# Rescheduling of the weight-mean, batch-norm-constant, padding and shortcut work around the end of the attention layers

A Trainium2 kernel in raw Bass, reviewed for correctness before it was run.

## The reference

~~~python
import numpy as np
import jax
import jax.numpy as jnp
def _softmax(x, axis=-1):
    return jax.nn.softmax(x, axis=axis)
def _gelu(x):
    return jax.nn.gelu(x, approximate=True)
def _silu(x):
    return jax.nn.silu(x)
def _sigmoid(x):
    return jax.nn.sigmoid(x)
def _layernorm(x, axis=-1, eps=1e-05):
    m = jnp.mean(x, axis=axis, keepdims=True)
    v = jnp.var(x, axis=axis, keepdims=True)
    return (x - m) / jnp.sqrt(v + eps)
def _scatter_add(tgt, idx, src, axis=0):
    return tgt.at[idx].add(src)
def _segment_sum(src, seg, n):
    return jax.ops.segment_sum(src, seg, n)
kernel_name = 'mk_conv_seq_d4_conv_nchw256_r4_f172ab'
def setup_inputs(seed: int=0):
    np.random.seed(seed)
    _w = jnp.asarray
    def _rec_inputs():
        import jax
        import jax.numpy as jnp
        _gk = jax.random.key(seed)
        x = 7.22e-05 + 1 * jax.random.normal(jax.random.fold_in(_gk, 1), (8, 64, 16, 16), jnp.float32)
        return x
    x = _rec_inputs()
    def _L0_conv_setup():
        import jax, jax.numpy as jnp
        import numpy as np
        key = jax.random.key(seed)
        ks = jax.random.split(key, 6)
        B, C, W, H = (8, 64, 16, 16)
        Cq, Cv = (C // 8, C // 2)
        x = jax.random.normal(ks[0], (B, C, W, H), dtype=jnp.float32)
        Wq = jax.random.normal(ks[1], (Cq, C), dtype=jnp.float32) / np.sqrt(C)
        Wk = jax.random.normal(ks[2], (Cq, C), dtype=jnp.float32) / np.sqrt(C)
        Wv = jax.random.normal(ks[3], (Cv, C), dtype=jnp.float32) / np.sqrt(C)
        Wo = jax.random.normal(ks[4], (C, Cv), dtype=jnp.float32) / np.sqrt(Cv)
        gamma = jax.random.normal(ks[5], (1,), dtype=jnp.float32) * 0.1
        return {'x': x, 'Wq': Wq, 'bq': jnp.zeros((Cq,), jnp.float32), 'Wk': Wk, 'bk': jnp.zeros((Cq,), jnp.float32), 'Wv': Wv, 'bv': jnp.zeros((Cv,), jnp.float32), 'Wo': Wo, 'bo': jnp.zeros((C,), jnp.float32), 'gamma': gamma}
    _L0_conv_all = _L0_conv_setup()
    _L0_conv_in = {k: v for k, v in _L0_conv_all.items() if k in ('Wq', 'bq', 'Wk', 'bk', 'Wv', 'bv', 'Wo', 'bo', 'gamma')}
    del _L0_conv_all
    def _L1_conv_setup():
        import jax, jax.numpy as jnp
        import numpy as np
        TEMPERATURE = 1.0
        key = jax.random.key(seed)
        ks = jax.random.split(key, 7)
        B, C, H, W = (4, 64, 16, 16)
        Cqk = C // 8
        s = 0.02
        return {'x': jax.random.normal(ks[0], (B, C, H, W), dtype=jnp.float32), 'Wq': jax.random.normal(ks[1], (Cqk, C), dtype=jnp.float32) * s, 'bq': jax.random.normal(ks[2], (Cqk,), dtype=jnp.float32) * s, 'Wk': jax.random.normal(ks[3], (Cqk, C), dtype=jnp.float32) * s, 'bk': jax.random.normal(ks[4], (Cqk,), dtype=jnp.float32) * s, 'Wv': jax.random.normal(ks[5], (C, C), dtype=jnp.float32) * s, 'bv': jax.random.normal(ks[6], (C,), dtype=jnp.float32) * s}
    _L1_conv_all = _L1_conv_setup()
    _L1_conv_in = {k: v for k, v in _L1_conv_all.items() if k in ('Wq', 'bq', 'Wk', 'bk', 'Wv', 'bv')}
    del _L1_conv_all
    def _L2_conv_setup():
        import jax, jax.numpy as jnp
        import numpy as np
        EPS = 1e-05
        def batch_norm(x, gamma, beta):
            mean = jnp.mean(x, axis=(0, 2, 3), keepdims=True)
            var = jnp.mean((x - mean) ** 2, axis=(0, 2, 3), keepdims=True)
            xhat = (x - mean) * jax.lax.rsqrt(var + EPS)
            return xhat * gamma[None, :, None, None] + beta[None, :, None, None]
        def quantize_w1bit(w):
            E = jax.lax.stop_gradient(jnp.mean(jnp.abs(w)))
            wq = E * jnp.sign(w)
            return w + jax.lax.stop_gradient(wq - w)
        def conv3x3(x, w):
            return jax.lax.conv_general_dilated(x, w, window_strides=(1, 1), padding=((1, 1), (1, 1)), dimension_numbers=('NCHW', 'OIHW', 'NCHW'))
        key = jax.random.key(seed)
        ks = jax.random.split(key, 3)
        B, Cin, Cout, H, W = (32, 64, 64, 56, 56)
        return {'x': jax.random.normal(ks[0], (B, Cin, H, W), jnp.float32), 'gamma0': jnp.ones((Cin,), jnp.float32), 'beta0': jnp.zeros((Cin,), jnp.float32), 'w0': jax.random.normal(ks[1], (Cout, Cin, 3, 3), jnp.float32) * 0.05, 'gamma1': jnp.ones((Cout,), jnp.float32), 'beta1': jnp.zeros((Cout,), jnp.float32), 'w1': jax.random.normal(ks[2], (Cout, Cout, 3, 3), jnp.float32) * 0.05}
    _L2_conv_all = _L2_conv_setup()
    _L2_conv_in = {k: v for k, v in _L2_conv_all.items() if k in ('gamma0', 'beta0', 'w0', 'gamma1', 'beta1', 'w1')}
    del _L2_conv_all
    def _L3_conv_setup():
        import jax, jax.numpy as jnp
        import numpy as np
        EPS = 1e-05
        key = jax.random.key(seed)
        k1, k2, k3 = jax.random.split(key, 3)
        B, C, H, W = (32, 64, 56, 56)
        Cq = C // 4
        x = jax.random.normal(k1, (B, C, H, W), jnp.float32)
        weight = jnp.eye(4, dtype=jnp.float32)[:, :, None] + 0.1 * jax.random.normal(k2, (4, 4, Cq), jnp.float32)
        bias = 0.1 * jax.random.normal(k3, (4, Cq), jnp.float32)
        return {'x': x, 'weight': weight, 'bias': bias}
    _L3_conv_all = _L3_conv_setup()
    _L3_conv_in = {k: v for k, v in _L3_conv_all.items() if k in ('weight', 'bias')}
    del _L3_conv_all
    return {'x': x, 'L0_conv_Wq': _L0_conv_in['Wq'], 'L0_conv_bq': _L0_conv_in['bq'], 'L0_conv_Wk': _L0_conv_in['Wk'], 'L0_conv_bk': _L0_conv_in['bk'], 'L0_conv_Wv': _L0_conv_in['Wv'], 'L0_conv_bv': _L0_conv_in['bv'], 'L0_conv_Wo': _L0_conv_in['Wo'], 'L0_conv_bo': _L0_conv_in['bo'], 'L0_conv_gamma': _L0_conv_in['gamma'], 'L1_conv_Wq': _L1_conv_in['Wq'], 'L1_conv_bq': _L1_conv_in['bq'], 'L1_conv_Wk': _L1_conv_in['Wk'], 'L1_conv_bk': _L1_conv_in['bk'], 'L1_conv_Wv': _L1_conv_in['Wv'], 'L1_conv_bv': _L1_conv_in['bv'], 'L2_conv_gamma0': _L2_conv_in['gamma0'], 'L2_conv_beta0': _L2_conv_in['beta0'], 'L2_conv_w0': _L2_conv_in['w0'], 'L2_conv_gamma1': _L2_conv_in['gamma1'], 'L2_conv_beta1': _L2_conv_in['beta1'], 'L2_conv_w1': _L2_conv_in['w1'], 'L3_conv_weight': _L3_conv_in['weight'], 'L3_conv_bias': _L3_conv_in['bias']}
def reference(x, L0_conv_Wq, L0_conv_bq, L0_conv_Wk, L0_conv_bk, L0_conv_Wv, L0_conv_bv, L0_conv_Wo, L0_conv_bo, L0_conv_gamma, L1_conv_Wq, L1_conv_bq, L1_conv_Wk, L1_conv_bk, L1_conv_Wv, L1_conv_bv, L2_conv_gamma0, L2_conv_beta0, L2_conv_w0, L2_conv_gamma1, L2_conv_beta1, L2_conv_w1, L3_conv_weight, L3_conv_bias):
    import jax
    import jax.numpy as jnp
    def _L0_conv_ref(x, Wq, bq, Wk, bk, Wv, bv, Wo, bo, gamma):
        import jax, jax.numpy as jnp
        import numpy as np
        B, C, W, H = x.shape
        N = W * H
        xf = x.reshape(B, C, N)
        q = jnp.einsum('oc,bcn->bno', Wq, xf) + bq
        k = jnp.einsum('oc,bcn->bon', Wk, xf) + bk[:, None]
        v = jnp.einsum('oc,bcn->bon', Wv, xf) + bv[:, None]
        energy = jnp.einsum('bno,bom->bnm', q, k)
        attn = jax.nn.softmax(energy, axis=-1)
        out = jnp.einsum('bcj,bij->bci', v, attn)
        out = jnp.einsum('oc,bcn->bon', Wo, out) + bo[:, None]
        out = out.reshape(B, C, W, H)
        return gamma * out + x
    def _L1_conv_ref(x, Wq, bq, Wk, bk, Wv, bv):
        import jax, jax.numpy as jnp
        import numpy as np
        TEMPERATURE = 1.0
        B, C, H, W = x.shape
        N = H * W
        xf = x.reshape(B, C, N)
        q = jnp.einsum('oc,bcn->bno', Wq, xf) + bq
        k = jnp.einsum('oc,bcn->bon', Wk, xf) + bk[:, None]
        attn = jax.nn.softmax(jnp.einsum('bno,bom->bnm', q, k), axis=-1)
        v = jnp.einsum('oc,bcn->bon', Wv, xf) + bv[:, None]
        out = jnp.einsum('bcn,bmn->bcm', v, attn).reshape(B, C, H, W)
        return x + out * TEMPERATURE
    def _L2_conv_ref(x, gamma0, beta0, w0, gamma1, beta1, w1):
        import jax, jax.numpy as jnp
        import numpy as np
        EPS = 1e-05
        def batch_norm(x, gamma, beta):
            mean = jnp.mean(x, axis=(0, 2, 3), keepdims=True)
            var = jnp.mean((x - mean) ** 2, axis=(0, 2, 3), keepdims=True)
            xhat = (x - mean) * jax.lax.rsqrt(var + EPS)
            return xhat * gamma[None, :, None, None] + beta[None, :, None, None]
        def quantize_w1bit(w):
            E = jax.lax.stop_gradient(jnp.mean(jnp.abs(w)))
            wq = E * jnp.sign(w)
            return w + jax.lax.stop_gradient(wq - w)
        def conv3x3(x, w):
            return jax.lax.conv_general_dilated(x, w, window_strides=(1, 1), padding=((1, 1), (1, 1)), dimension_numbers=('NCHW', 'OIHW', 'NCHW'))
        out = jax.nn.relu(batch_norm(x, gamma0, beta0))
        shortcut = x
        out = conv3x3(out, quantize_w1bit(w0))
        out = jax.nn.relu(batch_norm(out, gamma1, beta1))
        out = conv3x3(out, quantize_w1bit(w1))
        return out + shortcut
    def _L3_conv_ref(x, weight, bias):
        import jax, jax.numpy as jnp
        import numpy as np
        EPS = 1e-05
        B, C, H, W = x.shape
        Cq = C // 4
        N = B * H * W
        xq = jnp.transpose(x.reshape(B, 4, Cq, H, W), (1, 0, 2, 3, 4))
        mean = xq.mean(axis=(1, 3, 4))
        xc = xq - mean[:, None, :, None, None]
        perm = jnp.transpose(xc, (2, 0, 1, 3, 4)).reshape(Cq, 4, N)
        cov = jnp.einsum('cqn,cpn->cqp', perm, perm) / N
        A = cov + EPS * jnp.eye(4, dtype=x.dtype)
        L = jnp.linalg.cholesky(A)
        U = jnp.swapaxes(L, -1, -2)
        z = jax.scipy.linalg.solve_triangular(U, perm, lower=False)
        z = jnp.transpose(z.reshape(Cq, 4, B, H, W), (1, 2, 0, 3, 4))
        out = jnp.einsum('pqc,qbchw->pbchw', weight, z) + bias[:, None, :, None, None]
        return jnp.transpose(out, (1, 0, 2, 3, 4)).reshape(B, C, H, W)
    def _gn(v, G=32, eps=1e-05):
        B_, C_, H_, W_ = v.shape
        g = v.reshape(B_, G, C_ // G, H_, W_)
        m = jnp.mean(g, axis=(2, 3, 4), keepdims=True)
        s = jnp.var(g, axis=(2, 3, 4), keepdims=True)
        return ((g - m) / jnp.sqrt(s + eps)).reshape(v.shape)
    def _ln_c(v, eps=1e-06):
        m = jnp.mean(v, axis=1, keepdims=True)
        s = jnp.var(v, axis=1, keepdims=True)
        return (v - m) / jnp.sqrt(s + eps)
    def _ln_t(v, eps=1e-05):
        m = jnp.mean(v, axis=-1, keepdims=True)
        s = jnp.var(v, axis=-1, keepdims=True)
        return (v - m) / jnp.sqrt(s + eps)
    def _to_tokens(v):
        B_, C_, H_, W_ = v.shape
        return v.reshape(B_, C_, H_ * W_).transpose(0, 2, 1)
    def _from_tokens(t, like):
        B_, C_, H_, W_ = like.shape
        return t.transpose(0, 2, 1).reshape(B_, C_, H_, W_)
    x = _L0_conv_ref(x, L0_conv_Wq, L0_conv_bq, L0_conv_Wk, L0_conv_bk, L0_conv_Wv, L0_conv_bv, L0_conv_Wo, L0_conv_bo, L0_conv_gamma)
    x = _L1_conv_ref(x, L1_conv_Wq, L1_conv_bq, L1_conv_Wk, L1_conv_bk, L1_conv_Wv, L1_conv_bv)
    x = _L2_conv_ref(x, L2_conv_gamma0, L2_conv_beta0, L2_conv_w0, L2_conv_gamma1, L2_conv_beta1, L2_conv_w1)
    x = _L3_conv_ref(x, L3_conv_weight, L3_conv_bias)
    return x
_drawn_inputs = setup_inputs
def setup_inputs(seed=0):
    import zlib
    import numpy as np
    out = dict(_drawn_inputs(seed))
    spreads = {'L0_conv_bq': (0.0, 0.8),
     'L0_conv_bk': (0.0, 0.8),
     'L0_conv_bv': (0.0, 0.8),
     'L0_conv_bo': (0.0, 0.8),
     'L2_conv_gamma0': (1.0, 0.2),
     'L2_conv_beta0': (0.0, 0.1),
     'L2_conv_gamma1': (1.0, 0.2),
     'L2_conv_beta1': (0.0, 0.1)}
    factors = {'L1_conv_Wq': 8.0,
     'L1_conv_bq': 8.0,
     'L1_conv_Wk': 8.0,
     'L1_conv_bk': 8.0,
     'L1_conv_Wv': 4.996,
     'L1_conv_bv': 8.0}
    for name, (base, spread) in spreads.items():
        noise = np.random.default_rng([zlib.crc32(name.encode()), seed]).standard_normal(out[name].shape)
        drawn = base * np.exp(spread * noise) if base else spread * noise
        out[name] = jnp.asarray(drawn.astype(out[name].dtype))
    for name, factor in factors.items():
        out[name] = (out[name] * factor).astype(out[name].dtype)
    return out
~~~

## The kernel before

This version passed the check below.

Parts that the change does not touch are left out, as marked.

~~~python
from contextlib import ExitStack
import concourse.bass as bass
import numpy as np
from concourse import mybir
F32 = mybir.dt.float32
F16 = mybir.dt.float16
BF16 = mybir.dt.bfloat16
U32 = mybir.dt.uint32
ALU = mybir.AluOpType
ACT = mybir.ActivationFunctionType
AX = mybir.AxisListType
P = 128
B, C, H, W = 8, 64, 16, 16
G = 2
PAIRS = B // G
N = H * W
CH = N // P
FREE = PAIRS * N
LAYERS = 2
ITERS = LAYERS * PAIRS
CQ = C // 8
CV = C // 2
PARTS = ((0, 0), (0, 1), (1, 0), (1, 1), (0, 2), (2, 0), (1, 2), (2, 1))
SPLIT = 3
BLOCK = 32
PART_ROWS = (0, 64, 96)
MAX_ROW, LN_ROW = 0, 32
TAPS = 9
WP = W + 2
HALF = 512
Q = 4
CJ = C // Q
NTOT = B * N
BN_EPS = 1e-5
M2 = 2
WARM = (4, 13, 2, 9, 3, 15)
WARM_START = 6
E_SQUARE_MIN = 1e-37
FP16_ROOM = 128.0
(P_BQK0, P_BQK1, P_GAMMA, P_BO, P_BV0, P_BV1, P_BNG0, P_BNB0, P_BNG1, P_BNB1,
 P_BIAS3, P_BK_FIRST) = range(12)
P_W3 = 12
P_COLS = P_W3 + Q * Q
K_ID = 0
K_MH = K_ID + P
K_FIRST = K_MH + 1
K_AVG = K_FIRST
K_DIF = K_AVG + P
K_REP = K_DIF + P
K_ONES = K_REP + P
K_MASKJ = K_ONES + P
K_HOT = K_MASKJ + C
K_EXPO = K_HOT + Q
K_EPSN = K_EXPO + Q
K_OWN = K_EPSN + Q * Q
K_COLS = K_OWN + G * P
A_P0, A_V0, A_O0, A_P1, A_V1 = (P * n for n in range(5))
A_COLS = 5 * P
# ... lines 59 to 88 left out
def build(nc, x, attn_w, params, consts, select, conv_w, out):
    with ExitStack() as ctx:
        def sb(name, shape, dt=F32):
            return ctx.enter_context(nc.sbuf_tensor(name, shape, dt))
        def sem(name):
            return ctx.enter_context(nc.semaphore(name))
# ... lines 95 to 129 left out
        act32 = sb("act32", [P, FREE])
        base = sb("base", [P, N])
        conv_in = [[sb(f"conv_in{n}{g}", [P, PAIRS, H + 2, WP], F16) for g in range(G)] for n in range(2)]
        xc = sb("xc", [P, FREE])
# ... lines 134 to 147 left out
        hot01 = [sb(f"hot01{n}", [P, Q]) for n in range(2)]
        tt = sb("tt", [P, Q, 2 * Q])
        upd = sb("upd", [P, Q, 2 * Q])
        inv = sb("inv", [P, Q - 1])
# ... lines 152 to 155 left out
        res = sb("res", [P, PAIRS, N])
        banks = [ctx.enter_context(nc.psum_tensor(f"bank{n}", [P, HALF], F32)) for n in range(8)]
        pb_rep, pb_v, pb_pv = banks[0], banks[1], banks[3]
        pb_rows = pb_v[:, N:2 * N]
        pb_s, pb_t = [banks[n] for n in (2, 4, 5)], banks[6:8]
        pb_conv = [[banks[n] for n in ns] for ns in ((0, 1, 4, 5), (6, 7, 2, 0))]
        pb_small = banks[3]
        pb_e = banks[5]
        pb_yt = banks[4:6]
        pb_gram = banks[1]
        pb_out = pb_conv[1]
        pb_warm = banks[6]
        pb_mean = banks[4]
        R_COL = 64
        pb_taps = banks[2][:, N:N + C]
        pb_pivot = banks[1][:, N:N + 1]
        pb_bias = banks[4]
        pb_means = banks[2]
        x_in = [sem(f"x_in{n}") for n in range(PAIRS)]
        p0_in, vo0_in, aw1_in = sem("p0_in"), sem("vo0_in"), sem("aw1_in")
        prm_in, id_in, half_in, kst_in = sem("prm_in"), sem("id_in"), sem("half_in"), sem("kst_in")
        cw_in = [sem(f"cw_in{n}") for n in range(2)]
        pads_set = sem("pads_set")
        wv0_mm, wv0_set, const0_set = sem("wv0_mm"), sem("wv0_set"), sem("const0_set")
        gbo_set = sem("gbo_set")
# ... lines 181 to 185 left out
        s_mm, max_out = sem("s_mm"), sem("max_out")
        total_out, ln_out, shift_out = sem("total_out"), sem("ln_out"), sem("shift_out")
        max1_out, max2_out, ln1_out = sem("max1_out"), sem("max2_out"), sem("ln1_out")
        rows_mm, rows_out = sem("rows_mm"), sem("rows_out")
        shift_set, ones16_set = sem("shift_set"), sem("ones16_set")
        pow2_out = sem("pow2_out")
        t_mm, exp_out = sem("t_mm"), sem("exp_out")
        pv_mm, x_out = sem("pv_mm"), sem("x_out")
        dve_step, w3_set = sem("dve_step"), sem("w3_set")
        sign_out, taps_out = sem("sign_out"), sem("taps_out")
        wabs_out, e_mm = sem("wabs_out"), sem("e_mm")
# ... lines 197 to 207 left out
        conv_mm, stats_out, z0_out = sem("conv_mm"), sem("stats_out"), sem("z0_out")
        base_out, last_stats, x_last = sem("base_out"), sem("last_stats"), sem("x_last")
        yc_out, pre_out, xc_out = sem("yc_out"), sem("pre_out"), sem("xc_out")
        yt_mm, yt_out = sem("yt_mm"), sem("yt_out")
# ... lines 212 to 220 left out
        block = ctx.enter_context(nc.Block())
        def x_of(i):
            lay, b = divmod(i, PAIRS)
            return xs[lay][:, b * N:(b + 1) * N]
        def wait_x(eng, i):
            if i < PAIRS:
                eng.wait_ge(x_in[i], 16)
            else:
                eng.wait_ge(x_out, i - PAIRS + 1)
        def mixed(i):
            return pb_pv[:, 0:N] if i < ITERS - 1 else pb_rep[:, 0:N]
# ... lines 232 to 251 left out
        def _(sp):
            sp.dma_start(xs[0][:, quarter(0)], x[:, quarter(0)]).then_inc(x_in[0], 16)
            sp.dma_start(prm[:], params).then_inc(prm_in, 16)
            sp.dma_start(half[:], select).then_inc(half_in, 16)
            for b in range(2, PAIRS):
# ... lines 257 to 265 left out
                sp.dma_start(out[:, 2 * k * N:2 * (k + 1) * N].rearrange("p (a n) -> p a n", a=2),
                             res[:, 2 * k:2 * (k + 1)]).then_inc(stored, 16)
            sp.wait_ge(stored, 16 * 2)
        @block.gpsimd
        def _(pool):
            zeroed = [t[:].rearrange("p b r w -> p (b r w)").bitcast(U32) for t in conv_in[0] + conv_in[1]]
            nc.gpsimd.memset(shift[:], 0.0).then_inc(shift_set, 1)
            nc.gpsimd.memset(ones16[:], 1.0).then_inc(ones16_set, 1)
            pool.wait_ge(ones16_set, 1)
            for g in range(G):
                nc.gpsimd.memset(ones16[g * C + LN_ROW:(g + 1) * C], -1.0).then_inc(ones16_set, 1)
                pool.wait_ge(ones16_set, 2 + g)
            nc.gpsimd.memset(zeroed[0], 0).then_inc(pads_set, 1)
            def later_parts(i):
                pool.wait_ge(part0_out, i + 1)
                if i >= 2:
                    pool.wait_ge(part2_out, i - 1)
                some = cut[PART_ROWS[1]:P, i]
                nc.gpsimd.tensor_tensor(some, some, tops(some), ALU.subtract).then_inc(part1_out, 1)
                pool.wait_ge(part1_out, i)
                some = cut[PART_ROWS[2]:P, i]
                nc.gpsimd.tensor_tensor(some, some, tops(some), ALU.subtract).then_inc(part2_out, 1)
            def max_parts(i):
                pool.wait_ge(max_out, 2 * i + 2)
                if i >= 2:
                    pool.wait_ge(rows_mm, i - 1)
                nc.gpsimd.tensor_tensor(shifts_of(i, MAX_ROW + 1), shifts_of(i, MAX_ROW), shift_tops(i, MAX_ROW),
                                        ALU.subtract).then_inc(max1_out, 1)
                pool.wait_ge(max1_out, i + 1)
                nc.gpsimd.tensor_tensor(shifts_of(i, MAX_ROW + 2), shifts_of(i, MAX_ROW + 1),
                                        shift_tops(i, MAX_ROW + 1), ALU.subtract).then_inc(max2_out, 1)
            def ln_parts(i):
                pool.wait_ge(ln_out, i + 1)
                if i >= 2:
                    pool.wait_ge(rows_mm, i - 1)
                nc.gpsimd.tensor_tensor(shifts_of(i, LN_ROW + 1), shifts_of(i, LN_ROW), shift_tops(i, LN_ROW),
                                        ALU.subtract).then_inc(ln1_out, 1)
                pool.wait_ge(ln1_out, i + 1)
                nc.gpsimd.tensor_tensor(shifts_of(i, LN_ROW + 2), shifts_of(i, LN_ROW + 1),
                                        shift_tops(i, LN_ROW + 1), ALU.subtract).then_inc(shift_out, 1)
            pool.wait_ge(pads_set, 1)
            later_parts(1)
            pool.wait_ge(part2_out, 1)
            max_parts(0)
            ln_parts(0)
            pool.wait_ge(shift_out, 1)
            later_parts(2)
            pool.wait_ge(part2_out, 2)
            max_parts(1)
            ln_parts(1)
            pool.wait_ge(shift_out, 2)
            later_parts(3)
            pool.wait_ge(part2_out, 3)
            max_parts(2)
            for i in range(1, ITERS - 1):
                if i == ITERS - 2:
                    pool.wait_ge(prm_in, 16)
                    pool.wait_ge(x_out, PAIRS)
                    nc.gpsimd.tensor_scalar(base[:], x_of(ITERS - 1), prm[:, P_BV1:P_BV1 + 1], 1.0,
                                            ALU.add, ALU.mult).then_inc(base_out, 1)
                    pool.wait_ge(base_out, 1)
                ln_parts(i + 1)
                pool.wait_ge(shift_out, i + 2)
                if PAIRS <= i + 3 < ITERS:
                    later_parts(i + 3)
                    pool.wait_ge(part2_out, i + 3)
                if i + 2 < ITERS:
                    max_parts(i + 2)
                if i < len(zeroed):
                    pool.wait_ge(max2_out, i + 3)
                    nc.gpsimd.memset(zeroed[i], 0).then_inc(pads_set, 1)
                    pool.wait_ge(pads_set, i + 1)
            pool.wait_ge(id_in, 16)
            mh = kst[:, K_MH:K_MH + 1]
            for n in range(2):
                pool.wait_ge(sign_out, n + 1)
                pool.wait_ge(pow2_out, n + 1)
                nc.gpsimd.tensor_scalar(taps[n][:], sign[n][:], bn_t[n][:, 2:3], 1.0,
                                        ALU.mult, ALU.mult).then_inc(taps_out, 1)
            for n in range(2):
                pool.wait_ge(var_out, n + 1)
                if n == 1:
                    pool.wait_ge(lo1_out, PAIRS - 1)
                nc.gpsimd.tensor_tensor(rstd[n][:], mv[n][:, 1:2], mh, ALU.pow).then_inc(rstd_out, 1)
                pool.wait_ge(rstd_out, n + 1)
                pool.wait_ge(z0_out, n + 1)
                nc.gpsimd.tensor_tensor(bn_s[n][:], bn_t[n][:, 4:5], rstd[n][:], ALU.mult).then_inc(scale_out, 1)
                pool.wait_ge(scale_out, n + 1)
                nc.gpsimd.tensor_tensor(bn_b[n][:], mv[n][:, 0:1], bn_s[n][:], ALU.mult).then_inc(shift_part, 1)
                pool.wait_ge(shift_part, n + 1)
                nc.gpsimd.tensor_tensor(bn_b[n][:], bn_t[n][:, 5:6], bn_b[n][:], ALU.subtract).then_inc(shift0_set, 1)
                pool.wait_ge(shift0_set, n + 1)
                for q in range(1, PAIRS):
# ... lines 359 to 361 left out
                    else:
                        pool.wait_ge(hi1_out, n * (PAIRS - 2) + q - 1)
                    nc.gpsimd.tensor_tensor(padded(conv_in[n][1], lanes(0), q), img(act32[lanes(1), quarter(q)]),
                                            padded(conv_in[n][1], lanes(1), q), ALU.subtract).then_inc(lo1_out, 1)
            pool.wait_ge(lo1_out, 2 * (PAIRS - 1))
            expo = [kst[:, K_EXPO + q:K_EXPO + q + 1] for q in range(Q)]
            pivot = tt[:].rearrange("p i r -> p (i r)")[:, ::2 * Q + 1]
            pool.wait_ge(pivot_out, 1)
            nc.gpsimd.tensor_tensor(root[:], pivot[:, 0:2], kst[:, K_EXPO:K_EXPO + 2], ALU.pow).then_inc(root_out, 1)
            pool.wait_ge(root_out, 1)
            pool.wait_ge(pivot_out, 2)
            nc.gpsimd.tensor_tensor(root2[:], pivot[:, 2:3], expo[2], ALU.pow).then_inc(root2_out, 1)
            pool.wait_ge(root2_out, 1)
            pool.wait_ge(pivot_out, 3)
            nc.gpsimd.tensor_tensor(piv[:], pivot[:, 3:4], expo[3], ALU.pow).then_inc(piv_out, 1)
        @block.scalar
        def _(act):
# ... lines 379 to 381 left out
            nc.scalar.preload_act_table_set("natural_log_exp_and_others")
            act.wait_ge(prm_in, 16)
            def value_weights():
                nc.scalar.activation(gbo[:], prm[:, P_BO:P_BO + 1], ACT.Identity,
                                     scale=prm[:, P_GAMMA:P_GAMMA + 1]).then_inc(gbo_set, 1)
                act.wait_ge(wv0_mm, 1)
                nc.scalar.activation(wv0[:], pb_e[:, 0:P], ACT.Identity,
                                     scale=prm[:, P_GAMMA:P_GAMMA + 1]).then_inc(wv0_set, 1)
                act.wait_ge(gbo_set, 1)
                nc.scalar.activation(const0[:], pb_e[:, P:P + 1], ACT.Identity, scale=prm[:, P_GAMMA:P_GAMMA + 1],
                                     bias=gbo[:]).then_inc(const0_set, 1)
            def totals(i, g):
                act.wait_ge(max_out, 2 * i + g + 1)
                for t in range(CH):
                    n = g * CH + t
                    part = pb_s[(2 * i + g) % 3][:, t * N:(t + 1) * N]
                    nc.scalar.activation(part, part, ACT.Exp,
                                         bias=shift[:, i % 2, t, g * C + MAX_ROW:g * C + MAX_ROW + 1],
                                         accum_out=total[:, i % 2, n:n + 1]).then_inc(total_out, 1)
                if g == 1:
                    act.wait_ge(total_out, 4 * i + 4)
                    if i >= 2:
                        act.wait_ge(rows_mm, i - 1)
# ... lines 405 to 419 left out
            nc.scalar.activation(first[:, 1], pb_rep[0:G * BLOCK, 0:N], ACT.Identity,
                                 bias=prm[0:G * BLOCK, P_BK_FIRST:P_BK_FIRST + 1]).then_inc(first_k_out, 1)
            value_weights()
            totals(0, 0)
# ... lines 424 to 442 left out
            for n in range(2):
# ... lines 444 to 448 left out
                act.wait_ge(z0_out, n + 1)
                act.wait_ge(pads_set, 4)
                beta = bn_t[n][:, 5:6]
                rows = lanes(0)
# ... lines 453 to 498 left out
            for k in range(0, PAIRS, 2):
                act.wait_ge(fin_mm, k + 1)
                nc.scalar.activation(res[:, k], pb_out[k][:, 0:N], ACT.Identity,
                                     bias=prm[:, P_BIAS3:P_BIAS3 + 1]).then_inc(res_act, 1)
        @block.tensor
        def _(pe):
            mm = nc.tensor.matmul
            ident = kst[:, K_ID:K_ID + P]
            def value_weights():
                pe.wait_ge(vo0_in, 16)
                pe.wait_ge(prm_in, 16)
                mm(pb_e[:, 0:P], aw[0:C, A_V0:A_V0 + P], aw[0:C, A_O0:A_O0 + P], start=True, stop=True)
                mm(pb_e[:, P:P + 1], aw[0:C, A_O0:A_O0 + P], prm[0:C, P_BV0:P_BV0 + 1],
                   start=True, stop=True).then_inc(wv0_mm, 1)
            one = nc.const_aps.tensor(1.0, (P, 1), BF16)
            filler, filled = one.to_broadcast([P, P]), one.to_broadcast([P, HALF])
            def keep_warm(count, bank=pb_warm):
                for _ in range(count):
                    mm(bank[:], filler, filled, start=True, stop=True)
            def project(i):
# ... lines 519 to 523 left out
                w = A_P0 if i < PAIRS else A_P1
                mm(proj(i), aw[:, w:w + P], x_of(i), start=True, stop=True).then_inc(proj_mm, 1)
            def project_first():
                wait_x(pe, 0)
                pe.wait_ge(p0_in, 16)
                for n, (bank, done) in enumerate(((proj(0), proj_mm), (pb_rep[:, 0:N], first_k_mm))):
                    cols = n * G * CQ
                    mm(bank[0:G * BLOCK], aw[:, A_P0 + cols:A_P0 + cols + G * BLOCK], x_of(0), start=True, stop=True).then_inc(done, 1)
            def replicate(i):
                pe.wait_ge(part2_out, i)
# ... lines 534 to 560 left out
            def scores(i):
# ... lines 562 to 566 left out
                for g in range(G):
                    unit = 2 * i + g
                    if unit >= 3:
                        pe.wait_ge(total_out, CH * (unit - 2))
                    if unit == 2:
                        pe.wait_ge(const0_set, 1)
# ... lines 573 to 590 left out
            def add_shifts(i):
# ... lines 592 to 594 left out
                for g in range(G):
                    rows = slice(C * g, C * (g + 1))
                    mm(pb_t[g][:].rearrange("p (t n) -> p t n", t=CH), ones16[rows, :],
                       shift_t[rows, i % 2, :].unsqueeze(1).to_broadcast([C, CH, N]),
                       start=False, stop=True, skip_group_check=True).then_inc(t_mm, 1)
            def shifts_to_rows(i):
                pe.wait_ge(max2_out, i + 1)
                pe.wait_ge(shift_out, i + 1)
                pe.wait_ge(v_out, i + 1)
                tops = shift[:, i % 2].bitcast(BF16)
                for u in range(CH):
                    last = mm(pb_rows[:, u * P:(u + 1) * P], tops[:, u, 1::2], half[:, 0, :], start=True, stop=True)
                last.then_inc(rows_mm, 1)
            def mix(i):
                pe.wait_ge(v_out, i + 1)
                if i < ITERS - 1:
                    pe.wait_ge(part0_out, min(max(i + 4, PAIRS), ITERS))
                    if i >= 1:
                        pe.wait_ge(x_out, i)
                for g in range(G):
                    pe.wait_ge(exp_out, 2 * i + g + 1)
                    for t in range(CH):
                        last = mm(mixed(i)[g * C:(g + 1) * C], vt[:, i % 2, t, g * C:(g + 1) * C],
                                  probs[:, i % 2, g, t, :], start=(t == 0 and i < ITERS - 1), stop=(t == CH - 1),
                                  skip_group_check=(i == ITERS - 1))
                last.then_inc(pv_mm, 1)
            def last_shortcut():
                pe.wait_ge(base_out, 1)
                pe.wait_ge(id_in, 16)
                mm(mixed(ITERS - 1), ident, base[:], start=True, stop=False, skip_group_check=True)
            def weight_means():
                pe.wait_ge(kst_in, 16)
                pe.wait_ge(wabs_out, 2)
                pe.wait_ge(total_out, 2 * CH * (ITERS - 1))
                for n in range(2):
                    last = mm(pb_mean[:, n:n + 1], kst[:, K_ONES:K_ONES + P], wabs[n][:],
                              start=True, stop=True)
                last.then_inc(e_mm, 1)
            keep_warm(WARM_START, pb_t[0])
            project_first()
            project(1)
            scores(0)
            value_weights()
            project(2)
            replicate(1)
            values(0)
            scores(1)
            scores_t(0)
            shifts_to_rows(0)
            project(3)
            add_shifts(0)
            replicate(2)
            values(1)
            for i in range(ITERS):
                if PAIRS <= i + 3 < ITERS:
                    project(i + 3)
                if i + 2 < ITERS:
                    scores(i + 2)
                if i == ITERS - 2:
                    last_shortcut()
                    weight_means()
                if i + 1 < ITERS:
                    shifts_to_rows(i + 1)
                if i == ITERS - 2:
                    scores_t(ITERS - 1)
                    add_shifts(ITERS - 1)
                mix(i)
                if i + 2 < ITERS:
                    values(i + 2)
                if i + 3 < ITERS:
                    replicate(i + 3)
                if i + 1 < ITERS - 1:
                    scores_t(i + 1)
# ... lines 668 to 693 left out
            def transposed(q):
# ... lines 695 to 697 left out
                for k in range(2):
                    col = (2 * q + k) * P
                    last = nc.tensor.transpose(pb_yt[q % 2][:, k * P:(k + 1) * P], yc[:, col:col + P], ident)
                last.then_inc(yt_mm, 1)
            def gram(q):
                pe.wait_ge(yt_out, q + 1)
                for k in range(2 * q, 2 * q + 2):
                    for g in range(G):
                        last = mm(pb_gram[lanes(g), 0:C], yt[:, k, g, 0:C], yt[:, k, g, :],
                                  start=(k == 0), stop=(k == FREE // P - 1), skip_group_check=True)
                if q == PAIRS - 1:
                    last.then_inc(gram_mm, 1)
            pe.wait_ge(x_out, ITERS - 1)
            pe.wait_ge(stats0_out, PAIRS - 1)
            combine(0, range(PAIRS - 1))
            pe.wait_ge(last_stats, 1)
            combine(0, range(PAIRS - 1, PAIRS))
            keep_warm(WARM[1])
            pe.wait_ge(taps_out, 1)
            pe.wait_ge(x_last, 1)
            for q in range(PAIRS):
                conv(0, q)
            pe.wait_ge(eps1_set, 1)
            pe.wait_ge(stats_out, PAIRS - 1)
            combine(1, range(PAIRS - 1))
            pe.wait_ge(stats_out, PAIRS)
            combine(1, range(PAIRS - 1, PAIRS))
            pe.wait_ge(taps_out, 2)
            for k in range(TAPS):
                last = mm(pb_taps, half[:, 0, :], taps[1][:, k, :], start=(k == 0), stop=(k == TAPS - 1))
            last.then_inc(tap_mm, 1)
            keep_warm(WARM[3])
            pe.wait_ge(z0_out, 2)
            mm(pb_small[:, R_COL:R_COL + Q * Q], kst[:, K_REP:K_REP + P], kst[:, K_EPSN:K_EPSN + Q * Q],
# ... lines 732 to 750 left out
            gram(3)
            keep_warm(WARM[4])
            pe.wait_ge(sum_out, 1)
            mm(pb_means[:, 0:Q], kst[:, K_REP:K_REP + P], sum_q[:], start=True, stop=True).then_inc(means_mm, 1)
            mm(pb_bias[:, 0:1], kst[:, K_AVG:K_AVG + P], sum_all[:], start=True, stop=True).then_inc(sum_mm, 1)
            pe.wait_ge(cov_out, 1)
            mm(pb_small[:, R_COL:R_COL + Q * Q], kst[:, K_REP:K_REP + P],
               cov_q[:].rearrange("p i r -> p (i r)"), start=False, stop=True,
               skip_group_check=True).then_inc(cov_mm, 1)
            keep_warm(WARM[5])
            pe.wait_ge(fw_out, 1)
            weights = final_w[:].rearrange("p q j -> p (q j)")
# ... lines 763 to 770 left out
        def _(dve):
            ve = nc.vector
            steps = [0]
            def step(ins):
                ins.then_inc(dve_step, 1)
                steps[0] += 1
                dve.wait_ge(dve_step, steps[0])
            dve.wait_ge(prm_in, 16)
            def power_of_two(n):
                t, col = bn_t[n], (P_BNG0, P_BNG1)[n]
                step(ve.tensor_reduce(t[:, 0:1], prm[:, col:col + 2], AX.X, ALU.max, apply_absolute_value=True))
                step(ve.tensor_scalar(t[:, 1:2], t[:, 0:1], 1e-30, 1.0 / FP16_ROOM, ALU.max, ALU.mult))
                step(ve.tensor_scalar(t[:, 2:3].bitcast(U32), t[:, 1:2].bitcast(U32), 0x7F800000, None,
                                      ALU.bitwise_and))
                ve.reciprocal(t[:, 3:4], t[:, 2:3]).then_inc(pow2_out, 1)
                dve.wait_ge(pow2_out, n + 1)
                step(ve.tensor_scalar(t[:, 4:6], prm[:, col:col + 2], t[:, 3:4], None, ALU.mult))
            def weight_sum(n):
                dve.wait_ge(cw_in[n], 16)
                ve.tensor_reduce(wabs[n][:], cw[n][:], AX.XY, ALU.add,
                                 apply_absolute_value=True).then_inc(wabs_out, 1)
            def maxima(i, g):
                if i == 0:
                    dve.wait_ge(shift_set, 1)
                if i >= 2:
                    dve.wait_ge(rows_mm, i - 1)
                dve.wait_ge(s_mm, 2 * i + g + 1)
                ve.tensor_reduce(shift[:, i % 2, :, g * C + MAX_ROW],
                                 pb_s[(2 * i + g) % 3][:].rearrange("p (t n) -> p t n", t=CH),
                                 AX.X, ALU.max, negate=True).then_inc(max_out, 1)
            def first_parts(i):
                dve.wait_ge(proj_mm, i + 1)
                if i == 0:
                    ve.tensor_scalar(first[:, 0], proj(0)[0:G * BLOCK],
                                     prm[0:G * BLOCK, P_BQK0:P_BQK0 + 1], None,
                                     ALU.add).then_inc(part0_out, 1)
                    return
                bias = bias_of(i)
                ve.tensor_scalar(cut[:, i], proj(i), prm[:, bias:bias + 1], None, ALU.add).then_inc(part0_out, 1)
            def queries_keys(i):
                dve.wait_ge(rep_mm, i)
                ve.tensor_copy(qk[:, i].rearrange("p o n -> p (o n)"), pb_rep[:]).then_inc(qk_out, 1)
            def values_out(i):
# ... lines 814 to 816 left out
                ve.tensor_copy(vt[:, i % 2],
                               pb_v[:, 0:CH * P].rearrange("p (t c) -> p t c", t=CH)).then_inc(v_out, 1)
            def add_shortcut(i):
                lay, b = divmod(i, PAIRS)
                dve.wait_ge(pv_mm, i + 1)
                if i == 0:
                    dve.wait_ge(const0_set, 1)
                const = const0[:] if lay == 0 else prm[:, P_BV1:P_BV1 + 1]
                cols = slice(b * N, (b + 1) * N)
                ve.scalar_tensor_tensor(xs[lay + 1][:, cols], mixed(i), const, xs[lay][:, cols],
                                        ALU.add, ALU.add).then_inc(x_out, 1)
            def statistics(b):
                dve.wait_ge(x_out, ITERS - PAIRS + b + 1)
                some = stats[0][:, 6 * b:6 * b + 6]
                ve.bn_stats(some, xs[LAYERS][:, b * N:(b + 1) * N]).then_inc(stats0_out if b else stats0_raw, 1)
                if b == 0:
                    dve.wait_ge(stats0_raw, 1)
                    ve.tensor_scalar(some[:, M2:M2 + 1], some[:, M2:M2 + 1], BN_EPS * PAIRS * N, None,
                                     ALU.add).then_inc(stats0_out, 1)
            def mean_squares():
                dve.wait_ge(e_mm, 1)
                step(ve.tensor_copy(emean[:], pb_mean[:, 0:2]))
                step(ve.tensor_tensor(esq[:], emean[:, 0:1], emean[:, 0:1], ALU.mult))
            first_parts(0)
            first_parts(1)
            maxima(0, 0)
            maxima(0, 1)
            queries_keys(1)
            first_parts(2)
            maxima(1, 0)
            values_out(0)
            maxima(1, 1)
            first_parts(3)
            queries_keys(2)
            for i in range(ITERS):
                if i >= 1:
                    add_shortcut(i - 1)
                if i + 1 < ITERS:
                    values_out(i + 1)
                if i >= 1 and i + 2 < ITERS:
                    queries_keys(i + 2)
                if PAIRS <= i + 3 < ITERS:
                    first_parts(i + 3)
                if i + 2 < ITERS:
                    maxima(i + 2, 0)
                    maxima(i + 2, 1)
                if i == PAIRS + 1:
                    for n in range(2):
                        weight_sum(n)
                    power_of_two(0)
                if i >= PAIRS + 1:
                    statistics(i - PAIRS - 1)
                if i == ITERS - 2:
                    power_of_two(1)
                    ve.tensor_copy(tt[:, :, Q:2 * Q],
                                   prm[:, P_W3:P_W3 + Q * Q].rearrange("p (i r) -> p i r", i=Q)).then_inc(w3_set, 1)
                    mean_squares()
            dve.wait_ge(pv_mm, ITERS)
            ve.bn_stats(stats[0][:, 6 * 3:], mixed(ITERS - 1)).then_inc(last_stats, 1)
            dve.wait_ge(last_stats, 1)
            dve.wait_ge(kst_in, 16)
            def first_inputs(n):
                if n == 1:
                    dve.wait_ge(lo1_first, 1)
                step(ve.tensor_scalar(act32[:, quarter(0)], z0[n][:], rstd[n][:], bn_t[n][:, 5:6],
                                      ALU.mult, ALU.add))
                ve.tensor_scalar(padded(conv_in[n][1], lanes(1), 0), img(act32[lanes(1), quarter(0)]), 0.0, None,
                                 ALU.max).then_inc(hi1_first, 1)
                for g, done, lo_out in ((1, (hi1_first, n + 1), lo1_first), (0, (hi0_out, n * PAIRS + 1), lo0_out)):
# ... lines 886 to 905 left out
            for n in range(2):
                dve.wait_ge(comb_mm, n + 1)
                ve.bn_aggr(mv[n][:], pb_small[:, 0:2 * 6 * PAIRS]).then_inc(var_out, 1)
                dve.wait_ge(var_out, n + 1)
                t = bn_t[n]
                src = xs[LAYERS][:, quarter(0)] if n == 0 else pb_conv[0][0][:, 0:N]
                ve.tensor_scalar(z0[n][:], src, mv[n][:, 0:1], bn_t[n][:, 4:5], ALU.subtract,
                                 ALU.mult).then_inc(z0_out, 1)
                dve.wait_ge(rstd_out, n + 1)
                dve.wait_ge(z0_out, n + 1)
                dve.wait_ge(pads_set, 4)
                first_inputs(n)
                high_parts(n, 1)
                low_part(n, 1)
                if n == 0:
                    step(ve.tensor_scalar(esq[:], esq[:], E_SQUARE_MIN, None, ALU.max))
                    high_parts(0, 2)
                    low_part(0, 2)
                    conv0_statistics(0)
                    step(ve.reciprocal(einv[:], esq[:]))
                    high_parts(0, 3)
                    low_part(0, 3)
                    step(ve.tensor_scalar(eps1[:], einv[:], BN_EPS * PAIRS * N, None, ALU.mult))
                    dve.wait_ge(stats_out, 1)
                    ve.tensor_tensor(stats[1][:, M2:M2 + 1], stats[1][:, M2:M2 + 1], eps1[:],
                                     ALU.add).then_inc(eps1_set, 1)
                    conv0_statistics(1)
                    ve.tensor_scalar(nscale[:], emean[:, 1:2], -1.0 / (G * N), None, ALU.mult).then_inc(pivot_set, 1)
                    ve.tensor_scalar(nxm[:], mv[0][:, 0:1], -1.0, None, ALU.mult).then_inc(pivot_set, 1)
                    conv0_statistics(2)
                    conv0_statistics(3)
                else:
                    high_parts(1, 2)
                    low_part(1, 2)
                    high_parts(1, 3)
                    low_part(1, 3)
            for q in range(PAIRS):
                dve.wait_ge(conv_mm, PAIRS + q + 1)
                dve.wait_ge(xc_out, q + 1)
                ve.scalar_tensor_tensor(yc[:, quarter(q)], pb_conv[1][q][:, 0:N], emean[:, 1:2],
                                        xc[:, quarter(q)], ALU.mult, ALU.add,
                                        accum_out=sums[:, q:q + 1]).then_inc(yc_out, 1)
            dve.wait_ge(yc_out, PAIRS)
            step(ve.tensor_reduce(sum_all[:], sums[:], AX.X, ALU.add))
            ve.tensor_scalar(sum_q[:], hot, sum_all[:], None, ALU.mult).then_inc(sum_out, 1)
            dve.wait_ge(gram_mm, 1)
            step(ve.tensor_tensor(gmask[:].rearrange("p q j -> p (q j)"), pb_gram[:, 0:C],
                                  kst[:, K_MASKJ:K_MASKJ + C], ALU.mult))
            step(ve.tensor_reduce(cov[:, 0:Q], gmask[:], AX.X, ALU.add))
            ve.tensor_tensor(cov_q[:], cov[:].unsqueeze(1).to_broadcast([P, Q, Q]),
                             hot.unsqueeze(2).to_broadcast([P, Q, Q]),
                             ALU.mult).then_inc(cov_out, 1)
            dve.wait_ge(means_mm, 1)
            step(ve.tensor_copy(means[:], pb_means[:, 0:Q]))
            step(ve.tensor_tensor(dd[:], means[:].unsqueeze(2).to_broadcast([P, Q, Q]),
                                  means[:].unsqueeze(1).to_broadcast([P, Q, Q]), ALU.mult))
            dve.wait_ge(cov_mm, 1)
            dve.wait_ge(w3_set, 1)
            rep = pb_small[:, R_COL:R_COL + Q * Q].rearrange("p (i r) -> p i r", i=Q)
            step(ve.tensor_tensor(tt[:, :, 0:Q], rep, dd[:], ALU.subtract))
            def products(j):
                left, cols = Q - 1 - j, 2 * Q - 1 - j
                row = tt[:, j:j + 1, j + 1:].to_broadcast([P, left, cols])
                lij = tt[:, j, j + 1:Q].unsqueeze(2).to_broadcast([P, left, cols])
                return tt[:, j + 1:, j + 1:], upd[:, j + 1:, j + 1:], row, lij
            below, some, row, lij = products(0)
            step(ve.tensor_tensor(some, row, lij, ALU.mult))
            ve.scalar_tensor_tensor(below, below, tt[:, 0, 0:1], some,
                                    ALU.mult, ALU.subtract).then_inc(pivot_out, 1)
            for j in range(1, Q - 1):
                below, some, row, lij = products(j)
# ... lines 977 to 987 left out
            ve.scalar_tensor_tensor(final_w[:], kst[:, K_MASKJ:K_MASKJ + C].rearrange("p (q j) -> p q j", q=Q),
                                    piv[:], coef[:].unsqueeze(2).to_broadcast([P, Q, CJ]),
                                    ALU.mult, ALU.mult).then_inc(fw_out, 1)
            for k in range(1, PAIRS, 2):
                dve.wait_ge(fin_mm, k + 1)
                ve.tensor_scalar(res[:, k], pb_out[k][:, 0:N], prm[:, P_BIAS3:P_BIAS3 + 1], None,
                                 ALU.add).then_inc(res_dve, 1)
def kernel(**inputs):
    import concourse.bacc as bacc
# ... lines 997 to 1041 left out
    t = {name: nc.dram_tensor(name, v.shape, mybir.dt.from_np(v.dtype), kind="ExternalInput").ap()
         for name, v in arrays.items()}
    out = nc.dram_tensor("out", (P, FREE), F32, kind="ExternalOutput").ap()
# ... lines 1045 to 1051 left out
~~~

## The change

The change takes small side jobs out of the busy last attention trips and puts them where their engine has slack. GpSimd clears all four padded conv inputs at the start, VectorE prepares the first batch-norm power of two before the attention begins, and the copy of the final weights waits until after the first convolution's statistics. The matmul for the mean absolute weights now runs after the first batch-norm combine, into bank 7, and VectorE reads it between two parts of the conv input. The freed slot on TensorE gets three filler matmuls into bank 4 to keep the clock up, and the later filler drops from 13 to 11.

~~~diff
--- before.py
+++ after.py
@@ -32,10 +32,11 @@
 CJ = C // Q
 NTOT = B * N
 BN_EPS = 1e-5
 M2 = 2
-WARM = (4, 13, 2, 9, 3, 15)
+WARM = (4, 11, 2, 9, 3, 15)
 WARM_START = 6
+LAST_WAIT = 3
 E_SQUARE_MIN = 1e-37
 FP16_ROOM = 128.0
 (P_BQK0, P_BQK1, P_GAMMA, P_BO, P_BV0, P_BV1, P_BNG0, P_BNB0, P_BNG1, P_BNB1,
  P_BIAS3, P_BK_FIRST) = range(12)
@@ -164,9 +165,9 @@
         pb_yt = banks[4:6]
         pb_gram = banks[1]
         pb_out = pb_conv[1]
         pb_warm = banks[6]
-        pb_mean = banks[4]
+        pb_mean = banks[7]
         R_COL = 64
         pb_taps = banks[2][:, N:N + C]
         pb_pivot = banks[1][:, N:N + 1]
         pb_bias = banks[4]
@@ -274,9 +275,10 @@
             pool.wait_ge(ones16_set, 1)
             for g in range(G):
                 nc.gpsimd.memset(ones16[g * C + LN_ROW:(g + 1) * C], -1.0).then_inc(ones16_set, 1)
                 pool.wait_ge(ones16_set, 2 + g)
-            nc.gpsimd.memset(zeroed[0], 0).then_inc(pads_set, 1)
+            for n in range(len(zeroed)):
+                nc.gpsimd.memset(zeroed[n], 0).then_inc(pads_set, 1)
             def later_parts(i):
                 pool.wait_ge(part0_out, i + 1)
                 if i >= 2:
                     pool.wait_ge(part2_out, i - 1)
@@ -302,9 +304,9 @@
                                         ALU.subtract).then_inc(ln1_out, 1)
                 pool.wait_ge(ln1_out, i + 1)
                 nc.gpsimd.tensor_tensor(shifts_of(i, LN_ROW + 2), shifts_of(i, LN_ROW + 1),
                                         shift_tops(i, LN_ROW + 1), ALU.subtract).then_inc(shift_out, 1)
-            pool.wait_ge(pads_set, 1)
+            pool.wait_ge(pads_set, 4)
             later_parts(1)
             pool.wait_ge(part2_out, 1)
             max_parts(0)
             ln_parts(0)
@@ -317,25 +319,22 @@
             later_parts(3)
             pool.wait_ge(part2_out, 3)
             max_parts(2)
             for i in range(1, ITERS - 1):
-                if i == ITERS - 2:
-                    pool.wait_ge(prm_in, 16)
-                    pool.wait_ge(x_out, PAIRS)
-                    nc.gpsimd.tensor_scalar(base[:], x_of(ITERS - 1), prm[:, P_BV1:P_BV1 + 1], 1.0,
-                                            ALU.add, ALU.mult).then_inc(base_out, 1)
-                    pool.wait_ge(base_out, 1)
                 ln_parts(i + 1)
                 pool.wait_ge(shift_out, i + 2)
                 if PAIRS <= i + 3 < ITERS:
                     later_parts(i + 3)
                     pool.wait_ge(part2_out, i + 3)
                 if i + 2 < ITERS:
                     max_parts(i + 2)
-                if i < len(zeroed):
-                    pool.wait_ge(max2_out, i + 3)
-                    nc.gpsimd.memset(zeroed[i], 0).then_inc(pads_set, 1)
-                    pool.wait_ge(pads_set, i + 1)
+                if i == ITERS - 3:
+                    pool.wait_ge(max2_out, ITERS)
+                    pool.wait_ge(prm_in, 16)
+                    pool.wait_ge(x_out, PAIRS)
+                    nc.gpsimd.tensor_scalar(base[:], x_of(ITERS - 1), prm[:, P_BV1:P_BV1 + 1], 1.0,
+                                            ALU.add, ALU.mult).then_inc(base_out, 1)
+                    pool.wait_ge(base_out, 1)
             pool.wait_ge(id_in, 16)
             mh = kst[:, K_MH:K_MH + 1]
             for n in range(2):
                 pool.wait_ge(sign_out, n + 1)
@@ -624,9 +623,8 @@
                 mm(mixed(ITERS - 1), ident, base[:], start=True, stop=False, skip_group_check=True)
             def weight_means():
                 pe.wait_ge(kst_in, 16)
                 pe.wait_ge(wabs_out, 2)
-                pe.wait_ge(total_out, 2 * CH * (ITERS - 1))
                 for n in range(2):
                     last = mm(pb_mean[:, n:n + 1], kst[:, K_ONES:K_ONES + P], wabs[n][:],
                               start=True, stop=True)
                 last.then_inc(e_mm, 1)
@@ -651,9 +649,10 @@
                 if i + 2 < ITERS:
                     scores(i + 2)
                 if i == ITERS - 2:
                     last_shortcut()
-                    weight_means()
+                    pe.wait_ge(total_out, 2 * CH * (ITERS - 1))
+                    keep_warm(LAST_WAIT, banks[4])
                 if i + 1 < ITERS:
                     shifts_to_rows(i + 1)
                 if i == ITERS - 2:
                     scores_t(ITERS - 1)
@@ -711,8 +710,9 @@
             pe.wait_ge(stats0_out, PAIRS - 1)
             combine(0, range(PAIRS - 1))
             pe.wait_ge(last_stats, 1)
             combine(0, range(PAIRS - 1, PAIRS))
+            weight_means()
             keep_warm(WARM[1])
             pe.wait_ge(taps_out, 1)
             pe.wait_ge(x_last, 1)
             for q in range(PAIRS):
@@ -781,8 +781,10 @@
                 step(ve.tensor_reduce(t[:, 0:1], prm[:, col:col + 2], AX.X, ALU.max, apply_absolute_value=True))
                 step(ve.tensor_scalar(t[:, 1:2], t[:, 0:1], 1e-30, 1.0 / FP16_ROOM, ALU.max, ALU.mult))
                 step(ve.tensor_scalar(t[:, 2:3].bitcast(U32), t[:, 1:2].bitcast(U32), 0x7F800000, None,
                                       ALU.bitwise_and))
+            def by_power(n):
+                t, col = bn_t[n], (P_BNG0, P_BNG1)[n]
                 ve.reciprocal(t[:, 3:4], t[:, 2:3]).then_inc(pow2_out, 1)
                 dve.wait_ge(pow2_out, n + 1)
                 step(ve.tensor_scalar(t[:, 4:6], prm[:, col:col + 2], t[:, 3:4], None, ALU.mult))
             def weight_sum(n):
@@ -836,10 +838,12 @@
             def mean_squares():
                 dve.wait_ge(e_mm, 1)
                 step(ve.tensor_copy(emean[:], pb_mean[:, 0:2]))
                 step(ve.tensor_tensor(esq[:], emean[:, 0:1], emean[:, 0:1], ALU.mult))
+            power_of_two(0)
             first_parts(0)
             first_parts(1)
+            by_power(0)
             maxima(0, 0)
             maxima(0, 1)
             queries_keys(1)
             first_parts(2)
@@ -859,19 +863,16 @@
                     first_parts(i + 3)
                 if i + 2 < ITERS:
                     maxima(i + 2, 0)
                     maxima(i + 2, 1)
-                if i == PAIRS + 1:
+                if i == ITERS - 2:
                     for n in range(2):
                         weight_sum(n)
-                    power_of_two(0)
                 if i >= PAIRS + 1:
                     statistics(i - PAIRS - 1)
                 if i == ITERS - 2:
                     power_of_two(1)
-                    ve.tensor_copy(tt[:, :, Q:2 * Q],
-                                   prm[:, P_W3:P_W3 + Q * Q].rearrange("p (i r) -> p i r", i=Q)).then_inc(w3_set, 1)
-                    mean_squares()
+                    by_power(1)
             dve.wait_ge(pv_mm, ITERS)
             ve.bn_stats(stats[0][:, 6 * 3:], mixed(ITERS - 1)).then_inc(last_stats, 1)
             dve.wait_ge(last_stats, 1)
             dve.wait_ge(kst_in, 16)
@@ -917,8 +918,9 @@
                 first_inputs(n)
                 high_parts(n, 1)
                 low_part(n, 1)
                 if n == 0:
+                    mean_squares()
                     step(ve.tensor_scalar(esq[:], esq[:], E_SQUARE_MIN, None, ALU.max))
                     high_parts(0, 2)
                     low_part(0, 2)
                     conv0_statistics(0)
@@ -933,8 +935,10 @@
                     ve.tensor_scalar(nscale[:], emean[:, 1:2], -1.0 / (G * N), None, ALU.mult).then_inc(pivot_set, 1)
                     ve.tensor_scalar(nxm[:], mv[0][:, 0:1], -1.0, None, ALU.mult).then_inc(pivot_set, 1)
                     conv0_statistics(2)
                     conv0_statistics(3)
+                    ve.tensor_copy(tt[:, :, Q:2 * Q],
+                                   prm[:, P_W3:P_W3 + Q * Q].rearrange("p (i r) -> p i r", i=Q)).then_inc(w3_set, 1)
                 else:
                     high_parts(1, 2)
                     low_part(1, 2)
                     high_parts(1, 3)
~~~

## The check

The check is the build for the chip, then a run in the instruction-level simulator with its race detector on. The run must end, and the outputs must be finite and agree with the reference within bounds. The ways it can end:

A. it passes
B. a data race: two accesses to the same memory (SBUF, PSUM or DRAM) that nothing orders, a PSUM bank conflict among them
C. a semaphore race: a wait that different increments can meet, or an increment or clear that is not ordered with a wait and can change what the wait sees
D. deadlock or hang: instructions wait on each other for ever, whether the build finds the cycle, the simulator stops, or the run times out
E. NaN or inf turns up in an output or on the way
F. wrong values: finite, but they differ from the reference by more than the check allows
G. a read of memory that was never written or still holds another tile's data, or an access out of bounds
H. the build refuses the kernel: no space, an operand or instruction that the hardware rules do not allow, or a check of the builder such as low-precision accumulation
I. the chip stops the program with an error

## The review, before the run

**`kst` on TensorE (least trust).** The constants arrive by two DMAs. `id_in` evidently covers the identity and `K_MH`, since GpSimd waits only on it before using `mh`. `kst_in` covers the rest, from `K_FIRST` on.

In the old order the first TensorE use of that rest was `weight_means()` at `i == ITERS - 2`. It opens with `pe.wait_ge(kst_in, 16)`, which also covered every later use. Now `weight_means()` stands after both `combine(0, ...)` calls.

`combine` fills `pb_small[:, 0:2 * 6 * PAIRS]`, which `bn_aggr` reads, so each partition gets the fp32 statistics of both halves. That needs an fp32 selector, most likely the `G * P` columns at `K_OWN`. Its body is not shown.

The visible waits in front of it are `x_out`, `stats0_out` and `last_stats`. None carries `kst_in`: VectorE's own `dve.wait_ge(kst_in, 16)` comes after `last_stats`, and the GpSimd path behind `base_out` waits on `prm_in` and `x_out`. `last_shortcut` brings only `id_in`.

The author tends to wait once and lean on transitivity: GpSimd reads `K_EXPO` with no `kst_in` wait of its own. A duplicate wait inside `combine` is therefore possible but not expected. Without one, the DMA write of `kst` and the matmul read are unordered. The data would have landed in practice, so values would be right and only the race detector would object.

**Bank 7 (`pb_mean`).** Its last attention use is `pb_t[1]`, read by ScalarE's exponentials. `mix(7)` waits `exp_out` up to 16 before `weight_means`. VectorE reads it in `mean_squares` after `e_mm`. The next writer is conv(1,1), whose inputs come from VectorE work later than that read. Meanwhile filler uses bank 6 and conv 0 uses banks 0, 1, 4 and 5. Safe.

**Bank 4 filler.** Score units rotate over banks 2, 4 and 5. The last unit in bank 4 is 13, and its two exponentials bring `total_out` to 28 = `2 * CH * (ITERS - 1)`, which is waited on. The maxima read precedes them through `max_out`. The next writer is TensorE itself, in conv(0,2). Safe.

**`e_mm` and deadlock.** TensorE needs `wabs_out` at 2, which VectorE gives at `i == 6`, before `last_stats`. VectorE waits `e_mm` only after `comb_mm`, and TensorE issues the means right after that combine. No cycle.

**`base`.** The end of trip 5 is the same place as the old start of trip 6. `max_parts` 0 to 7 gives `max2_out` = 8 = `ITERS`, and `x_out` ≥ 4 covers `x_of(7)`. `max_parts(7)` needs `max_out` 16 and `rows_mm` 6, both produced before TensorE blocks in `last_shortcut`. Safe.

**Pads.** Four memsets into four separate tensors give `pads_set` = 4, and the visible waits ask for 4. No partial count is used. Safe.

**`bn_t`.** `prm_in` is waited first. Columns 0 to 2 finish through `step`, then `by_power` makes columns 3 to 5. `pow2_out` reaches 1 and then 2, as GpSimd expects. Safe.

**`emean`, `esq`.** They are written before the clamp on `esq`, `einv`, `eps1` and `nscale`. Both writes go through `step`, which waits for them, and the visible users come later in VectorE order. Safe.

**`tt` right half.** It is copied before `w3_set` is waited on, and `prm` is long resident. Safe.

**Numerics.** No arithmetic changes. The two mean columns each use `start=True`. The Trainium skill's "PSUM — Partial Sum Buffer" page says this clears the written bits and not the data, so column 0 survives.

Chances: A 0.37, B 0.55, C 0.01, D 0.02, E 0.01, F 0.01, G 0.02, H 0.01, I 0.00.

Forecast: B.

## The result

The version failed with a data race.

~~~text
RaceCondition: Single-core race (core 0)
READ(kst) without proper synchronization with prior op WRITE(kst) that updates kst_in to 16, but this READ only waited on kst_in >= 0. The prior op is SDMA packets on HWDGE queue of SP (qSPDynamicHW) engines 0,1,2,3,4,5,6,7,8,9,10,11,12,13,14,15 (#9 on engine 0).
Prior Instruction I-61 :  SP DMACopy out=[dt.float32@kst_set+129:[[985, 128], [1, 856]]] in=[dt.float32@consts_set+129:[[985, 128], [1, 856]]] queue=qSPDynamicHW mode=Copy oob_is_err=True cce_op=AluOpType.bypass single_packet=False ant_dge_precooked=True  update:S[kst_in]+=16
Current Instruction I-820 :  PE Matmult wait:S[stats0_out]>=3 out=[dt.float32@bank3_set:[[512, 128], [1, 18]]] in=[dt.float32@stats0_set:[[24, 128], [1, 18]], dt.float32@kst_set+729:[[985, 128], [1, 128]]] start_tensor_calc=True stop_tensor_calc=True tile_size=(128, 128) tile_position=(0, 0) 
~~~

## The repair

A later version passed the same check. Against the failing version:

~~~diff
--- before.py
+++ after.py
@@ -616,19 +616,18 @@
                         last = mm(mixed(i)[g * C:(g + 1) * C], vt[:, i % 2, t, g * C:(g + 1) * C],
                                   probs[:, i % 2, g, t, :], start=(t == 0 and i < ITERS - 1), stop=(t == CH - 1),
                                   skip_group_check=(i == ITERS - 1))
                 last.then_inc(pv_mm, 1)
             def last_shortcut():
                 pe.wait_ge(base_out, 1)
                 pe.wait_ge(id_in, 16)
                 mm(mixed(ITERS - 1), ident, base[:], start=True, stop=False, skip_group_check=True)
             def weight_means():
-                pe.wait_ge(kst_in, 16)
                 pe.wait_ge(wabs_out, 2)
                 for n in range(2):
                     last = mm(pb_mean[:, n:n + 1], kst[:, K_ONES:K_ONES + P], wabs[n][:],
                               start=True, stop=True)
                 last.then_inc(e_mm, 1)
             keep_warm(WARM_START, pb_t[0])
             project_first()
             project(1)
             scores(0)
@@ -701,18 +700,19 @@
             def gram(q):
                 pe.wait_ge(yt_out, q + 1)
                 for k in range(2 * q, 2 * q + 2):
                     for g in range(G):
                         last = mm(pb_gram[lanes(g), 0:C], yt[:, k, g, 0:C], yt[:, k, g, :],
                                   start=(k == 0), stop=(k == FREE // P - 1), skip_group_check=True)
                 if q == PAIRS - 1:
                     last.then_inc(gram_mm, 1)
             pe.wait_ge(x_out, ITERS - 1)
+            pe.wait_ge(kst_in, 16)
             pe.wait_ge(stats0_out, PAIRS - 1)
             combine(0, range(PAIRS - 1))
             pe.wait_ge(last_stats, 1)
             combine(0, range(PAIRS - 1, PAIRS))
             weight_means()
             keep_warm(WARM[1])
             pe.wait_ge(taps_out, 1)
             pe.wait_ge(x_last, 1)
             for q in range(PAIRS):
~~~

## Which parts matter

Each of these was run through the same check:

- only the part of the repair at lines 625 to 625 (from `pe.wait_ge(kst_in, 16)`) of the failing version: failed with a data race, as before
- only the part of the repair at lines 710 to 710 (from `pe.wait_ge(stats0_out, PAIRS - 1)`) of the failing version: passed the check

## Why

**The fault.** The code shown guards `kst` with two semaphores, `id_in` and `kst_in`. The tool names the DMA behind `kst_in`: it writes `kst_set+129`, 856 columns wide, and adds 16 to `kst_in`. Adding up the constants gives `K_FIRST` = 129 and `K_COLS` = 985, so that DMA brings everything from `K_FIRST` to the end. The refused read is a matmul operand at `kst_set+729`, 128 columns wide. `K_OWN` comes to 713 + 16 = 729, so the read is the first half of the `K_OWN` block, inside what `kst_in` guards.

The instruction waits on `stats0_out` at 3, which is `PAIRS - 1`. It takes 18 columns of `stats0_set` and writes 18 columns of bank 3, which is `pb_small`. Three parts of six statistics are 18 columns. This is the `combine(0, range(PAIRS - 1))` call right after `pe.wait_ge(stats0_out, PAIRS - 1)`.

Before the change, TensorE met `pe.wait_ge(kst_in, 16)` inside `weight_means()`, called at `i == ITERS - 2`. TensorE's program order then covered every later `kst` read, `combine` included. The change moves the `weight_means()` call behind both `combine(0, ...)` calls and the wait travels with it. The same wait now stands after the first reads that need it.

No other wait fills the gap. VectorE's `dve.wait_ge(kst_in, 16)` comes after it has issued and waited for `last_stats`, so neither `x_out`, `stats0_out` nor `last_stats` carries it to TensorE. `last_shortcut` waits for `id_in` and `base_out`, and in the code shown the `base_out` chain waits on `prm_in`, `max2_out` and `x_out`. The tool sums this up as "this READ only waited on kst_in >= 0".

**The repair.** It puts `pe.wait_ge(kst_in, 16)` in front of `pe.wait_ge(stats0_out, PAIRS - 1)`. TensorE now waits for the full DMA count before either `combine` call and before `weight_means()`. This is a cure and not a silenced check, because the read cannot be issued until the DMA has signalled completion. With this line alone the version passed.

The repair also deletes the wait inside `weight_means()`. That deletion alone failed with the same race, so it cures nothing. With the earlier wait in place the old one is merely redundant.

Because the one added line passes with the rest of the change untouched, the other moves are cleared under this check, among them bank 7 for `pb_mean`, the fillers in bank 4, the early pads, the new place of `base`, and the split of `power_of_two`.

**Not settled.** The message does not say whether the constants had in fact landed when the matmul read them, so nothing shows whether the values in the failing run were right. Only the first `combine` read is reported. By the printed order the second call also stood ahead of the wait, but the failing run does not name it.

## On a chip

A run on a chip could go wrong: the matmul could read `kst` columns that the DMA has not yet written, and the batch statistics could then be wrong, with nothing in the code shown to flag it. The Trainium skill's page "DMA: Bandwidth & Descriptors" says that only the full increment of 16 means all data has landed, and TensorE had no wait for it before this read. How likely that is, with the read coming near the end of the attention trips, is not shown by any run.

## The review in hindsight

The review was right in letter and cause. The deciding step was to ask what else the moved wait had covered: "which also covered every later use". It then walked the waits left in front of `combine` and found "None carries `kst_in`". It saw that VectorE's own `kst_in` wait stands after `last_stats` and so cannot help TensorE. It also inferred from `bn_aggr` and the constant layout that `combine` would read the columns at `K_OWN`. The tool's offset 729 is exactly that block.

One statement went further than its support: "The data would have landed in practice, so values would be right". Nothing in the code or the result measures when the DMA finishes relative to that matmul. The forecast did not depend on it.

## What to carry to other kernels

When a helper that contains a semaphore wait is moved later, list every access on that engine between the old place and the new one, writes as well as reads, and ask which of them relied on that wait through program order. Another engine's wait for the same semaphore helps only if a signal it sends after that wait reaches this engine, directly or through a chain of further waits and signals, before the access. Put the wait in front of the engine's first use of the data, outside any helper that may be rescheduled.
